# A change to a kernel

A Trainium2 kernel in raw Bass. Each change is traced through the code before it is run; then its result is given, and at the end why.

## The inputs

From the reference program:

~~~python
kernel_name = 'mk_decoder_preln_d2_seqx_r8_3a7bba'
~~~

The reference program's inputs, by name, type and shape:

~~~text
x: float32 [8, 256, 256]
ctx_2048: float32 [8, 1601, 256]
mask_BxS2_ik0: int32 [8, 1601]
L0_attn_rope_cache: float32 [512, 128]
L0_attn_position_ids: int32 [1, 512]
L0_attn_W_qkvz: float32 [256, 12288]
L0_attn_W_ba: float32 [256, 64]
L0_attn_conv_w: float32 [8192, 4]
L0_attn_dt_bias: float32 [32]
L0_attn_A_log: float32 [32]
L0_attn_norm_w: float32 [128]
L0_attn_W_out: float32 [4096, 256]
L0_xattn_Wq: float32 [256, 256]
L0_xattn_bq: float32 [256]
L0_xattn_Wk: float32 [256, 256]
L0_xattn_bk: float32 [256]
L0_xattn_Wv: float32 [256, 256]
L0_xattn_bv: float32 [256]
L0_xattn_Wo: float32 [256, 256]
L0_xattn_bo: float32 [256]
L0_xattn_ln_gamma: float32 [256]
L0_xattn_ln_beta: float32 [256]
L0_xattn_residual_scale: float32 []
L0_ffn_Wr: float32 [256, 8]
L0_ffn_Wg: float32 [8, 256, 256]
L0_ffn_Wu: float32 [8, 256, 256]
L0_ffn_Wd: float32 [8, 256, 256]
L1_attn_q1_w: float32 [256, 256]
L1_attn_k1_w: float32 [256, 256]
L1_attn_q2_w: float32 [256, 256]
L1_attn_k2_w: float32 [256, 256]
L1_attn_v_w: float32 [256, 256]
L1_attn_o_w: float32 [256, 256]
L1_attn_lambda_param: float32 [16]
L1_xattn_W_qkv: float32 [768, 256]
L1_xattn_W_o: float32 [256, 256]
L1_xattn_beta_q: float32 []
L1_xattn_beta_k: float32 []
L1_xattn_gate: float32 []
L1_xattn_log_tau: float32 []
L1_ffn_router_logits: float32 [256, 8]
L1_ffn_gating_einsum: float32 [8, 2, 256, 256]
L1_ffn_linear: float32 [8, 256, 256]
L1_ffn_per_expert_scale: float32 [8]
L1_ffn_router_scale: float32 [256]
~~~

## The kernel

This version passes the check below. Parts that the changes do not touch are left out, as marked.

~~~python
from contextlib import ExitStack, contextmanager
import concourse.bass as bass
import numpy as np
from concourse import mybir
P = 128
B, T, D = 8, 256, 256
TILES = B * T // P
KT = D // P
E, FF = 8, 256
LN_EPS = 1e-5
F32 = mybir.dt.float32
BF16 = mybir.dt.bfloat16
# ... lines 13 to 21 left out
    def sem(name):
        taken.append(nc.alloc_semaphore(name=name))
        return taken[-1]
    c["sem"] = sem
# ... lines 26 to 28 left out
def constants(nc, c, sb, sem):
    c["ident"] = sb("ident", [P, P], F32)
# ... lines 31 to 34 left out
    ident, ones, mhalf, zrow = c["ident"], c["ones"], c["mhalf"], c["zrow"]
    with nc.Block() as block:
        @block.gpsimd
        def _(pool):
            pool.memset(ident[:, :], 0.0).then_inc(const_set, 1)
# ... lines 40 to 43 left out
            pool.affine_select(out=ident[:, :], in_=ident[:, :], compare_op=ALU.not_equal, fill=1.0, base=0,
# ... lines 45 to 60 left out
def layer_norm(nc, name, c, x_sb, xnT, extra=None, ssq=None, w_scale=None):
    n_ex = extra[0].shape[2] if extra else 0
    with ExitStack() as ctx:
        sb = lambda n, s, d=F32: ctx.enter_context(nc.sbuf_tensor(f"{name}_{n}", s, d))
        ps = lambda n, s, d=F32: ctx.enter_context(nc.psum_tensor(f"{name}_{n}", s, d))
        sem = lambda n: c["sem"](f"{name}_{n}")
# ... lines 67 to 87 left out
        with nc.Block() as block:
# ... lines 89 to 124 left out
            def _(pool):
                pool.wait_ge(mean_var_done, TILES)
                pool.tensor_scalar(vare[:, :], mv[:, :, 1], LN_EPS, None, ALU.add).then_inc(vare_done, 1)
# ... lines 128 to 130 left out
            def _(pe):
# ... lines 132 to 135 left out
                with pe.Fori(0, TILES // 2) as i:
                    for s in range(2):
                        pe.wait_ge(xn_done, 2 * i + s + 1)
                        pe.wait_ge(xT_copied, 4 * i)
                        for k in range(KT):
                            mm = pe.transpose(ps_t[s][:, k * P:(k + 1) * P], xn[:, s, k * P:(k + 1) * P],
                                              c["ident"][:, :])
# ... lines 143 to 152 left out
            def _(act):
                with act.Fori(0, TILES // 2) as i:
                    for s in range(2):
# ... lines 156 to 158 left out
                        act.copy(xT[:, s, :], ps_t[s][:, :]).then_inc(xT_copied, 1)
                        act.copy(xnT[:, :, bass.ds((2 * i + s) * P, P)],
                                 ps_t[s][:, :].rearrange("p (k t) -> p k t", k=KT)).then_inc(xT_copied, 1)
def router(nc, name, c, logits, wc, ssq=None, expert_scale=None):
    with ExitStack() as ctx:
        sb = lambda n, s, d=F32: ctx.enter_context(nc.sbuf_tensor(f"{name}_{n}", s, d))
        sem = lambda n: c["sem"](f"{name}_{n}")
# ... lines 166 to 171 left out
        before = sb("before", [P, E, E])
# ... lines 173 to 179 left out
        with nc.Block() as block:
# ... lines 181 to 185 left out
            def _(pool):
# ... lines 187 to 190 left out
                if ssq is not None:
                    pool.tensor_scalar(rs[:, :], ssq[:, :], 1e-6, None, ALU.add).then_inc(mask_set, 1)
# ... lines 193 to 199 left out
            def _(dve):
# ... lines 201 to 212 left out
                after(dve.tensor_reduce(mx[:, :], lg[:, :, :], AX.X, ALU.max))
# ... lines 214 to 224 left out
                after(dve.tensor_reduce(rank[:, :, :], ge[:, :, :, :], AX.X, ALU.add))
                after(dve.scalar_tensor_tensor(out=wc[:, :, :], in0=rank[:, :, :], scalar=2.0, in1=pe_[:, :, :],
                                               op0=ALU.is_lt, op1=ALU.mult))
                after(dve.tensor_reduce(den[:, :], wc[:, :, :], AX.X, ALU.add))
# ... lines 229 to 235 left out
def experts(nc, name, c, x_sb, xnT, wc, w_gu, w_dn, func):
    U = 4
    with ExitStack() as ctx:
        sb = lambda n, s, d=F32: ctx.enter_context(nc.sbuf_tensor(f"{name}_{n}", s, d))
        ps = lambda n, s, d=F32: ctx.enter_context(nc.psum_tensor(f"{name}_{n}", s, d))
        sem = lambda n: c["sem"](f"{name}_{n}")
# ... lines 242 to 254 left out
        with nc.Block() as block:
# ... lines 256 to 268 left out
            def _(pe):
                pe.wait_ge(w_loaded, 32 * E)
                with pe.Fori(0, TILES // 2) as i:
                    for s in range(2):
# ... lines 273 to 276 left out
                        with pe.Fori(0, E // U) as j:
# ... lines 278 to 284 left out
                            def turn(u):
                                pe.wait_ge(h_done, n0 + u + 3)
                                pe.wait_ge(hT_done, n0 + u)
                                for k in range(KT):
                                    mm = pe.transpose(ps_h[u % 2][:, k * P:(k + 1) * P], h[:, u % 2, k * P:(k + 1) * P],
                                                      c["ident"][:, :])
# ... lines 291 to 311 left out
            def _(act):
                act.sem_inc(hT_done, 1)
                with act.Fori(0, TILES // 2) as i:
                    for s in range(2):
                        with act.Fori(0, E // U) as j:
# ... lines 317 to 321 left out
                            def copy_hT(u):
                                act.wait_ge(h_turned, n0 + u + 1)
                                act.wait_ge(down_done, n0 + u - 1 if u >= 1 else n0)
                                act.copy(hT[:, u % 2, :], ps_h[u % 2][:, 0:FF]).then_inc(hT_done, 1)
# ... lines 326 to 333 left out
            def _(dve):
                dve.sem_inc(h_done, 2)
                with dve.Fori(0, TILES // 2) as i:
                    for s in range(2):
# ... lines 338 to 347 left out
                        dve.tensor_tensor(x_sb[:, 2 * i + s, :], ps_o[s][:, 0:D], x_sb[:, 2 * i + s, :],
                                          ALU.add).then_inc(x_added, 1)
# ... lines 350 to 367 left out
VH = HV // G
CH = T // P
LEVELS = 7
# ... lines 371 to 373 left out
def gdn_gates(nc, name, c, ba, ins, gates, gc_rows):
    with ExitStack() as ctx:
        sb = lambda n, s, d=F32: ctx.enter_context(nc.sbuf_tensor(f"{name}_{n}", s, d))
        ps = lambda n, s, d=F32: ctx.enter_context(nc.psum_tensor(f"{name}_{n}", s, d))
        sem = lambda n: c["sem"](f"{name}_{n}")
# ... lines 379 to 391 left out
        with nc.Block() as block:
# ... lines 393 to 420 left out
            def _(pe):
# ... lines 422 to 426 left out
                for a in range(4):
                    mm = pe.transpose(ps_r[:, a * P:(a + 1) * P], gc[:, 4 * a:4 * a + 4, :].rearrange("p t h -> p (t h)"),
                                      c["ident"][:, :])
                mm.then_inc(pe_step, 1)
            @block.vector
            def _(dve):
                dve.wait_ge(loaded, 32)
                dve.tensor_tensor(u[:, :, :], ba[:, :, HV:2 * HV], per_head(dtb), ALU.add).then_inc(dve_step, 1)
# ... lines 435 to 440 left out
                dve.tensor_tensor(g[:, :, :], g[:, :, :], au[:, :, :], ALU.add).then_inc(dve_step, 1)
# ... lines 442 to 454 left out
def gdn_main(nc, name, c, x_sb, xnT, ins, gates, gc_rows):
    with ExitStack() as ctx:
        sb = lambda n, s, d=F32: ctx.enter_context(nc.sbuf_tensor(f"{name}_{n}", s, d))
        ps = lambda n, s, d=F32: ctx.enter_context(nc.psum_tensor(f"{name}_{n}", s, d))
        sem = lambda n: c["sem"](f"{name}_{n}")
        beta, gc, eg, beg, kd = (gates[n] for n in ("beta", "gc", "eg", "beg", "kd"))
        ident = c["ident"]
        wq = sb("wq", [P, 2, KT, 3, 512])
        wz, wo = sb("wz", [P, 2, KT, 512]), sb("wo", [P, 2, VH, D])
# ... lines 464 to 466 left out
        neg_mask = sb("neg_mask", [P, LEVELS, 64])
        neg_mask0 = sb("neg_mask0", [P, P])
        eps_t, qk_scale = sb("eps_t", [P, CH, 4]), sb("qk_scale", [P, CH, 4])
        xb = sb("xb", [P, 2, KT, T])
# ... lines 471 to 478 left out
        X, XT = sb("X", [P, CH, VH, P]), sb("XT", [P, CH, VH, P])
        Y = sb("Y", [P, LEVELS - 1, CH, VH, P])
        sq = sb("sq", [P, CH, 512])
        ssq, r = sb("ssq", [P, CH, 4]), sb("r", [P, CH, 4])
        nrm = sb("nrm", [P, CH, 4, P])
        qkT = sb("qkT", [P, CH, 4, P])
        kdk = sb("kdk", [P, VH, P])
        vb = sb("vb", [P, CH, VH, P])
        vn = sb("vn", [P, CH, VH, P])
        S = sb("S", [P, VH, P])
        t1 = sb("t1", [P, VH, P])
        sz = sb("sz", [P, CH, VH, P])
        og = X
        oss, orr = sb("oss", [P, CH, VH]), sb("orr", [P, CH, VH])
        ogT = nrm
        PJ = [ps(f"PJ{k}", [P, 512]) for k in range(2)]
        IY = [ps(f"IY{k}", [P, 512]) for k in range(2)]
        IX = [ps(f"IX{k}", [P, 512]) for k in range(2)]
        GB = [ps(f"GB{k}", [P, 512]) for k in range(2)]
        const_loaded, const_set, w_ready = sem("const_loaded"), sem("const_set"), sem("w_ready")
        wq_loaded, wzo_loaded, wo_scaled = sem("wq_loaded"), sem("wzo_loaded"), sem("wo_scaled")
        gcb_loaded = [sem(f"gcb_loaded{k}") for k in range(2)]
        x_loaded = [sem(f"x_loaded{k}") for k in range(2)]
# ... lines 502 to 515 stand in the diff
        M_done, A_done, X0_step, Y_masked, kdk_done, r1_step, sz_done = (
            sem("M_done"), sem("A_done"), sem("X0_step"), sem("Y_masked"), sem("kdk_done"), sem("r1_step"), sem("sz_done"))
        og_step, oss_done, orr_step, orr_done, ogn_done, x_added, zeroed = (
            sem("og_step"), sem("oss_done"), sem("orr_step"), sem("orr_done"), sem("ogn_done"), sem("x_added"), sem("zeroed"))
        heads4 = lambda t, cc: t[:, cc, :, :].rearrange("p u n -> p (u n)")
        cols = lambda bank: bank[:, :].rearrange("p (u n) -> p u n", u=4)
        def channels(bank, m):
            return bank[:, :].rearrange("p (k h w n) -> p k h w n", k=2, h=2, w=2)[:, m // 2, :, m % 2, :]
        def blocks(t, cc, l, odd):
            return t[:, cc, :, :].rearrange("p u (n w b) -> p u n w b", w=2, b=1 << l)[:, :, :, odd, :]
        def split(bank, l, odd):
            return bank[:, :].rearrange("p (u n w b) -> p u n w b", u=VH, w=2, b=1 << l)[:, :, :, odd, :]
        def packed(bank_half, l):
            return bank_half.rearrange("p (u n b) -> p u n b", u=VH, b=1 << l)
        def run(eng, one):
            with eng.Fori(0, NG) as g:
                with eng.Fori(0, B // 2 - 1) as h:
                    one(g * B + h * 2, g, h * 2, 0, g * (B // 2) + h, g, h * 2 + 1, False)
                    one(g * B + h * 2 + 1, g, h * 2 + 1, 1, g * (B // 2) + h, g, h * 2 + 2, False)
                one(g * B + B - 2, g, B - 2, 0, g * (B // 2) + B // 2 - 1, g, B - 1, False)
                one(g * B + B - 1, g, B - 1, 1, g * (B // 2) + B // 2 - 1, g + 1, 0, True)
        NL = LEVELS - 1
        with nc.Block() as block:
            @block.sync
            def _(sp):
                def load_x(b1, g1, s1):
                    sp.dma_start(xb[:, s1, :, :], xnT[:, :, bass.ds(b1 * T, T)]).then_inc(x_loaded[s1], 16)
                    sp.dma_start(xt[:, s1, :, :], xnT[:, :, bass.ds(b1 * T + (g1 % 2) * P, P)]).then_inc(x_loaded[s1], 16)
                def load_weights(g1):
                    sp.dma_start(wq[:, g1 % 2, :, :, :], ins["gdn_wq"][g1]).then_inc(wq_loaded, 16)
                    sp.dma_start(wz[:, g1 % 2, :, :], ins["gdn_wz"][g1]).then_inc(wzo_loaded, 16)
                    sp.dma_start(wo[:, g1 % 2, :, :], ins["gdn_wo"][g1]).then_inc(wzo_loaded, 16)
# ... lines 548 to 553 left out
                def one(i, g, b, s, pair, gn, bn, last):
# ... lines 555 to 559 left out
                    sp.wait_ge(z_done, i * 2)
# ... lines 561 to 570 left out
                sp.wait_ge(wzo_loaded, 32 * (NG + 1))
                sp.wait_ge(x_loaded[0], 32 * (1 + NG * (B // 2)))
            @block.gpsimd
            def _(pool):
# ... lines 575 to 585 left out
                pool.memset(Y[:, :, :, :, :], 0.0).then_inc(zeroed, 1)
                pool.wait_ge(const_set, 7)
                pool.wait_ge(const_loaded, 64)
                def one(i, g, b, s, pair, gn, bn, last):
# ... lines 590 to 592 left out
                    for cc in range(CH):
                        gci = gc[:, b * 2 + cc, bass.ds(g * VH, VH)].unsqueeze(2)
                        for t, m in ((dl, mask_lo), (du, mask_up)):
# ... lines 596 to 599 left out
                            pool.tensor_tensor(t[:, cc, :, :], t[:, cc, :, :], bcast(m[:, :].unsqueeze(1), [P, VH, P]),
                                               ALU.add).then_inc(decayed, 1)
                    pool.wait_ge(ssq_done, i * 2 + 2)
                    pool.tensor_tensor(ssq[:, :, :], ssq[:, :, :], eps_t[:, :, :], ALU.add).then_inc(r_step, 1)
# ... lines 604 to 614 left out
                    for cc in range(CH):
                        pool.wait_ge(M_done, i * 2 + cc + 1)
                        pool.tensor_tensor(X[:, cc, :, :], dl[:, cc, :, :], bcast(neg_mask0[:, :].unsqueeze(1), [P, VH, P]),
                                           ALU.mult).then_inc(X0_step, 1)
                        pool.wait_ge(X0_step, i * 4 + 2 * cc + 1)
                        pool.tensor_tensor(X[:, cc, :, :], X[:, cc, :, :], bcast(ident[:, :].unsqueeze(1), [P, VH, P]),
                                           ALU.add).then_inc(X0_step, 1)
                    for cc in range(CH):
                        pool.wait_ge(oss_done, i * 2 + cc + 1)
                        pool.tensor_tensor(oss[:, cc, :], oss[:, cc, :], eps_t[:, cc, :], ALU.add).then_inc(orr_step, 1)
# ... lines 625 to 633 left out
            def _(pe):
                def proj(i1, g1, s1, k):
                    if k >= 2:
                        pe.wait_ge(raw_copied, i1 * 4 + k - 1)
                    for kt in range(KT):
                        lhs = xt[:, s1, kt, :] if k < 2 else xb[:, s1, kt, (k - 2) * P:(k - 1) * P]
                        mm = pe.matmul(PJ[k % 2][:, :], lhs, wq[:, g1 % 2, kt, min(k, 2), :],
                                       start=(kt == 0), stop=(kt == KT - 1))
# ... lines 642 to 644 left out
                for k in range(4):
                    proj(0, 0, 0, k)
                pe.wait_ge(const_loaded, 64)
                pe.wait_ge(zeroed, 2)
                def one(i, g, b, s, pair, gn, bn, last):
                    i1, s1 = i + 1, 1 - s
                    def turn_qk(cc):
                        pe.wait_ge(conv_done, i * 4 + 2)
                        pe.wait_ge(vn_copied, i * 2)
                        pe.wait_ge(ogT_copied, i * 2)
                        for m in range(4):
                            mm = pe.transpose(channels(GB[cc], m), qkv[:, s, m, cc * P:(cc + 1) * P], ident[:, :])
                        mm.then_inc(qk_turned, 1)
                    def turn_v(cc):
                        pe.wait_ge(conv_done, i * 4 + 4)
                        pe.wait_ge(x_added, i)
                        for m in range(4):
                            mm = pe.transpose(channels(IX[cc], m), qkv[:, s, 4 + m, cc * P:(cc + 1) * P], ident[:, :])
                        mm.then_inc(v_turned, 1)
                    def turn_back(cc):
                        pe.wait_ge(nrm_done, i * 2 + cc + 1)
# ... lines 666 to 671 stand in the diff
                        pe.wait_ge(wq_loaded, (g + 2) * 16)
                    pe.wait_ge(x_loaded[s1], (pair + 1) * 32 if s1 else (pair + 2) * 32)
                    pe.wait_ge(raw_copied, i * 4 + 4)
                    pe.wait_ge(sz_done, i * 2)
                    proj(i1, gn, s1, 0)
                    turn_v(0)
                    turn_v(1)
                    proj(i1, gn, s1, 1)
                    turn_back(0)
                    turn_back(1)
                    proj(i1, gn, s1, 2)
                    pe.wait_ge(qkT_copied, i * 2 + 2)
                    pe.wait_ge(og_step, i * 3)
                    for n, (bank, m0, done) in enumerate(((IY[0], 2, kk_done), (IY[1], 0, qk_done))):
                        for cc in range(CH):
                            for kh in range(2):
                                mm = pe.matmul(bank[:, (2 * cc + kh) * P:(2 * cc + kh + 1) * P], qkT[:, cc, 2 + kh, :],
                                               qkT[:, cc, m0 + kh, :], start=True, stop=True)
                        mm.then_inc(done, 1)
                    proj(i1, gn, s1, 3)
                    for cc in range(CH):
                        pe.wait_ge(X0_step, i * 4 + 2 * cc + 2)
                        pe.wait_ge(A_done, i * 2 + 2)
                        for u in range(VH):
                            mm = pe.transpose(IY[cc][:, u * P:(u + 1) * P], X[:, cc, u, :], ident[:, :])
# ... lines 697 to 703 stand in the diff
                                               blocks(XT, cc, l, 1)[:, u, :, :], start=True, stop=True)
                            mm.then_inc(y_done, 1)
# ... lines 706 to 736 stand in the diff
                    pe.wait_ge(kdk_done, i + 1)
# ... lines 738 to 744 stand in the diff
                    four(GB[0], lambda u: XT[:, 1, u, :], lambda u: vb[:, 1, u, :]).then_inc(vn_done, 1)
                    pe.wait_ge(vn_copied, i * 2 + 2)
                    four(IY[1], lambda u: du[:, 1, u, :], lambda u: vn[:, 1, u, :]).then_inc(o_done, 1)
                    for cc, bank in enumerate((GB[1], IX[0])):
                        pe.wait_ge(ogn_done, i * 2 + cc + 1)
                        for u in range(VH):
                            mm = pe.transpose(bank[:, u * P:(u + 1) * P], og[:, cc, u, :], ident[:, :])
                        mm.then_inc(og_turned, 1)
                    for cc in range(CH):
                        pe.wait_ge(ogT_copied, i * 2 + cc + 1)
                        pe.wait_ge(og_step, i * 3 + 3)
                        pe.wait_ge(wo_scaled, g + 1)
                        for u in range(VH):
                            mm = pe.matmul(IX[1][:, cc * D:(cc + 1) * D], ogT[:, cc, u, :], wo[:, g % 2, u, :],
                                           start=(u == 0), stop=(u == VH - 1))
                    mm.then_inc(out_done, 1)
                run(pe, one)
            @block.scalar
            def _(act):
                def copy_raw(i1, k):
                    act.wait_ge(proj_done, i1 * 4 + k + 1)
                    act.copy(raw[:, 2 * k:2 * k + 2, TAPS - 1:], PJ[k % 2][:, :].rearrange("p (m t) -> p m t", m=2)
                             ).then_inc(raw_copied, 1)
                def tanh(i1, k):
                    act.wait_ge(conv_step, i1 * 32 + 8 * k + 8)
                    act.wait_ge(conv_done, i1 * 4 + k)
                    act.activation(th[:, :, :], cv[:, 2 * k:2 * k + 2, :], ACT.Tanh).then_inc(tanh_done, 1)
                act.wait_ge(zeroed, 2)
                for k in range(4):
                    copy_raw(0, k)
                for k in range(4):
                    tanh(0, k)
                def one(i, g, b, s, pair, gn, bn, last):
                    i1 = i + 1
                    for cc in range(CH):
                        act.wait_ge(qk_turned, i * 2 + cc + 1)
                        act.activation(sq[:, cc, :], GB[cc][:, :], ACT.Square).then_inc(squared, 1)
                    copy_raw(i1, 0)
                    for n, (t, cc) in enumerate(((dl, 0), (du, 0), (dl, 1), (du, 1))):
                        act.wait_ge(decayed, i * 4 + n + 1)
                        act.activation(heads4(t, cc), heads4(t, cc), ACT.Exp,
                                       scale=(-1.0 if t is dl else 1.0)).then_inc(exped, 1)
                        if n == 0:
                            copy_raw(i1, 1)
                    for cc in range(CH):
                        act.wait_ge(back_turned, i * 2 + cc + 1)
                        act.copy(qkT[:, cc, :, :].rearrange("p m n -> p (m n)"), GB[cc][:, :]).then_inc(qkT_copied, 1)
                    copy_raw(i1, 2)
# ... lines 793 to 814 stand in the diff
                        act.wait_ge(og_step, i * 3 + (1 if cc == 0 else 3))
                        act.activation(sq[:, cc, :], heads4(og, cc), ACT.Square, scale=float(DH) ** -0.5
                                       ).then_inc(og_squared, 1)
                    for cc, bank in enumerate((GB[1], IX[0])):
                        act.wait_ge(og_turned, i * 2 + cc + 1)
                        act.copy(heads4(ogT, cc), bank[:, :]).then_inc(ogT_copied, 1)
                run(act, one)
            @block.vector
            def _(dve):
                def conv_tap(i1, g1, k, j, m):
                    t = 2 * k + m
                    n = 8 * k + 2 * (TAPS - 1 - j) + m
                    w = cw[:, g1, t, j:j + 1]
                    if j == TAPS - 1:
                        if m == 0:
                            dve.wait_ge(raw_copied, i1 * 4 + k + 1)
                        dve.tensor_scalar(cv[:, t, :], raw[:, t, j:j + T], w, None, ALU.mult).then_inc(conv_step, 1)
                    else:
                        dve.wait_ge(conv_step, i1 * 32 + n - 1)
                        dve.scalar_tensor_tensor(out=cv[:, t, :], in0=raw[:, t, j:j + T], scalar=w, in1=cv[:, t, :],
                                                 op0=ALU.mult, op1=ALU.add).then_inc(conv_step, 1)
                def conv_end(i1, k, s1):
                    dve.wait_ge(tanh_done, i1 * 4 + k + 1)
                    dve.scalar_tensor_tensor(out=qkv[:, s1, 2 * k:2 * k + 2, :], in0=th[:, :, :], scalar=1.0,
                                             in1=cv[:, 2 * k:2 * k + 2, :], op0=ALU.add, op1=ALU.mult).then_inc(conv_done, 1)
                def conv_pieces(i1, g1, s1):
                    pieces = []
                    for k in range(4):
                        for j in range(TAPS - 1, -1, -1):
                            for m in range(2):
                                pieces.append((conv_tap, i1, g1, k, j, m))
                        pieces.append((conv_end, i1, k, s1))
                    order = []
                    for k in range(4):
                        taps = pieces[9 * k:9 * k + 8]
                        order += taps[:4] + ([pieces[9 * k - 1]] if k else []) + taps[4:]
                    return order + [pieces[35]]
# ... lines 852 to 856 left out
                def one(i, g, b, s, pair, gn, bn, last):
                    i1, s1 = i + 1, 1 - s
                    bt = lambda t, cc: t[:, b * 2 + cc, bass.ds(g * VH, VH)]
                    for cc in range(CH):
                        dve.wait_ge(squared, i * 2 + cc + 1)
                        dve.tensor_reduce(ssq[:, cc, :], sq[:, cc, :].rearrange("p (m n) -> p m n", m=4), AX.X,
                                          ALU.add).then_inc(ssq_done, 1)
                    for cc in range(CH):
                        dve.wait_ge(v_turned, i * 2 + cc + 1)
                        dve.wait_ge(vn_done, i * 2)
                        dve.tensor_tensor(vb[:, cc, :, :], cols(IX[cc]), bcast(bt(beta, cc).unsqueeze(2), [P, VH, P]),
                                          ALU.mult).then_inc(vb_done, 1)
                    for cc in range(CH):
                        dve.wait_ge(r_done, i + 1)
                        dve.wait_ge(kdk_done, i)
                        dve.tensor_tensor(nrm[:, cc, :, :], cols(GB[cc]), bcast(r[:, cc, :].unsqueeze(2), [P, 4, P]),
                                          ALU.mult).then_inc(nrm_done, 1)
                    dve.wait_ge(kk_done, i + 1)
                    for cc in range(CH):
                        dve.wait_ge(exped, i * 4 + 2 * cc + 1)
                        for u in range(VH):
                            mm = dve.scalar_tensor_tensor(
                                out=dl[:, cc, u, :], in0=IY[0][:, (2 * cc + u // 2) * P:(2 * cc + u // 2 + 1) * P],
                                scalar=beta[:, b * 2 + cc, bass.ds(g * VH + u, 1)], in1=dl[:, cc, u, :],
                                op0=ALU.mult, op1=ALU.mult)
                        mm.then_inc(M_done, 1)
                    dve.wait_ge(qk_done, i + 1)
                    for cc in range(CH):
                        dve.wait_ge(exped, i * 4 + 2 * cc + 2)
                        dve.tensor_tensor(du[:, cc, :, :].rearrange("p (k w) n -> p k w n", k=2),
                                          bcast(cols(IY[1])[:, 2 * cc:2 * cc + 2, :].unsqueeze(2), [P, 2, 2, P]),
# ... lines 888 to 907 stand in the diff
                                             op0=ALU.mult, op1=ALU.mult).then_inc(og_step, 1)
                    dve.wait_ge(ks_done, i + 1)
                    dve.tensor_tensor(t1[:, :, :], cols(IX[0]), bcast(bt(beg, 1).unsqueeze(2), [P, VH, P]),
                                      ALU.mult).then_inc(r1_step, 1)
                    dve.wait_ge(r1_step, i * 2 + 1)
                    dve.tensor_tensor(vb[:, 1, :, :], vb[:, 1, :, :], t1[:, :, :], ALU.subtract).then_inc(r1_step, 1)
# ... lines 914 to 919 stand in the diff
                    dve.wait_ge(o_done, i * 2 + 2)
                    dve.wait_ge(og_step, i * 3 + 2)
                    dve.wait_ge(r1_step, i * 2 + 2)
                    dve.tensor_tensor(t1[:, :, :].rearrange("p u n -> p (u n)"), IY[1][:, :], heads4(og, 1),
                                      ALU.add).then_inc(w_ready, 1)
                    dve.wait_ge(w_ready, i + 2)
                    dve.scalar_tensor_tensor(out=og[:, 1, :, :], in0=t1[:, :, :], scalar=0.5, in1=sz[:, 1, :, :],
                                             op0=ALU.mult, op1=ALU.mult).then_inc(og_step, 1)
                    dve.wait_ge(og_squared, i * 2 + 2)
                    dve.tensor_reduce(oss[:, 1, :], sq[:, 1, :].rearrange("p (m n) -> p m n", m=4), AX.X,
                                      ALU.add).then_inc(oss_done, 1)
                    for cc in range(CH):
                        dve.wait_ge(orr_done, i * 2 + cc + 1)
                        dve.wait_ge(og_step, i * 3 + 3)
                        dve.tensor_tensor(og[:, cc, :, :], og[:, cc, :, :], bcast(orr[:, cc, :].unsqueeze(2), [P, VH, P]),
                                          ALU.mult).then_inc(ogn_done, 1)
                    dve.wait_ge(out_done, i + 1)
                    xs = x_sb[:, bass.ds(b * 2, 2), :]
                    dve.tensor_tensor(xs, IX[1][:, :].rearrange("p (c d) -> p c d", c=CH), xs, ALU.add).then_inc(x_added, 1)
                def scale_wo(g):
                    dve.wait_ge(wzo_loaded, (g + 1) * 32)
# ... lines 941 to 960 left out
def gdn_layouts(a):
# ... lines 962 to 982 left out
    m = np.zeros((P, LEVELS, 64), np.float32)
    for l in range(LEVELS):
# ... lines 985 to 1006 left out
def stack_q(nc, name, c, xnT, w_dram, b_dram, q_parts):
    NC = B * T // 512
    with ExitStack() as ctx:
        sb = lambda n, s, d=F32: ctx.enter_context(nc.sbuf_tensor(f"{name}_{n}", s, d))
        ps = lambda n, s, d=F32: ctx.enter_context(nc.psum_tensor(f"{name}_{n}", s, d))
        sem = lambda n: c["sem"](f"{name}_{n}")
# ... lines 1013 to 1017 left out
        bank = [ps(f"bank{m}", [P, 512]) for m in range(2)]
# ... lines 1019 to 1021 left out
        with nc.Block() as block:
# ... lines 1023 to 1035 left out
            def _(pe):
                pe.wait_ge(loaded, 16 if b_dram is None else 32)
                with pe.Fori(0, NC) as n:
                    for m in range(KT):
                        pe.wait_ge(qf_done, n * KT)
                        for kt in range(KT):
                            mm = pe.matmul(bank[m][:, :], w[:, kt, m * P:(m + 1) * P],
                                           xnT[:, kt, bass.ds(n * 512, 512)], start=(kt == 0), stop=(kt == KT - 1))
                        mm.then_inc(q_done, 1)
            @block.vector
            def _(dve):
                dve.wait_ge(loaded, 16 if b_dram is None else 32)
                with dve.Fori(0, NC) as n:
                    for m in range(KT):
# ... lines 1050 to 1052 left out
                        else:
                            dve.tensor_scalar(qf[:, :], bank[m][:, :], bias[:, m:m + 1], None, ALU.add).then_inc(qf_done, 1)
# ... lines 1055 to 1059 left out
def xattn0(nc, name, c, x_sb, ins):
# ... lines 1061 to 1066 left out
    with ExitStack() as ctx:
        sb = lambda n, s, d=F32: ctx.enter_context(nc.sbuf_tensor(f"{name}_{n}", s, d))
        ps = lambda n, s, d=F32: ctx.enter_context(nc.psum_tensor(f"{name}_{n}", s, d))
        sem = lambda n: c["sem"](f"{name}_{n}")
# ... lines 1071 to 1118 left out
        assert max(AT) < NU
# ... lines 1120 to 1132 left out
        with nc.Block() as block:
# ... lines 1134 to 1176 left out
            def _(pool):
# ... lines 1178 to 1180 left out
                def one(b, s, pair, more):
                    pool.wait_ge(ln_done, b + 1)
                    pool.tensor_tensor(rstd[:, :], mv[:, :, 1], eps_t[:, :], ALU.add).then_inc(rstd_step, 1)
# ... lines 1184 to 1187 left out
            def _(pe):
                def piece(b1, k):
# ... lines 1190 to 1196 left out
                    if kind == "k":
                        for kt in range(KT):
                            mm = pe.matmul(bank[:, 0:w], wk[:, kt, what * P:(what + 1) * P], ctxc[:, n % 2, kt, 0:w],
                                           start=(kt == 0), stop=(kt == KT - 1))
                    else:
                        for a, j in enumerate(what):
                            r = rows_of(j)
                            for kt in range(KT):
                                mm = pe.matmul(bank[0:r, a * D:(a + 1) * D], ctxc[:, n % 2, kt, j * P - k0:j * P - k0 + r],
                                               wv[:, kt, :], start=(kt == 0), stop=(kt == KT - 1))
# ... lines 1207 to 1210 left out
                def one(b, s, pair, more):
# ... lines 1212 to 1252 left out
                    for t in range(CH):
                        for kt in range(KT):
                            mm = pe.transpose(bank[:, t * D + kt * P:t * D + (kt + 1) * P], av[:, t, kt * P:(kt + 1) * P],
                                              c["ident"][:, :])
                    mm.then_inc(av_turned, 1)
                    pe.wait_ge(avT_copied, b + 1)
                    for t in range(CH):
                        for kt in range(KT):
                            mm = pe.matmul(KV[1][:, t * D:(t + 1) * D], avT[:, t, kt * P:(kt + 1) * P], wo[:, kt, :],
                                           start=(kt == 0), stop=(kt == KT - 1))
# ... lines 1263 to 1278 left out
            def _(dve):
# ... lines 1280 to 1283 left out
                dve.tensor_scalar(off[:, :, :], off[:, :, :], -CLIP, None, ALU.add).then_inc(prep, 1)
# ... lines 1285 to 1287 left out
                def take(b1, s1, k):
# ... lines 1289 to 1292 left out
                    if kind == "k":
                        nk = b1 * NK + kcount[k]
                        dve.wait_ge(parts_stored, (b1 * len(CHUNKS) + n) * 16)
                        dve.tensor_scalar(kf[:, 0:w], bank[:, 0:w], bk[:, what:what + 1], None, ALU.add).then_inc(kv_taken, 1)
# ... lines 1297 to 1300 left out
                    else:
                        for a, j in enumerate(what):
                            r = rows_of(j)
                            mm = dve.tensor_tensor(vv[0:r, s1, j, :, 0:HD],
                                                   bank[0:r, a * D:(a + 1) * D].rearrange("p (h d) -> p h d", d=HD),
                                                   bv[0:r, :].rearrange("p (h d) -> p h d", d=HD), ALU.add)
# ... lines 1307 to 1309 left out
                def one(b, s, pair, more):
# ... lines 1311 to 1330 left out
                    dve.tensor_scalar(tot[:, :, :], tot[:, :, :], 1e-8, None, ALU.add).then_inc(n_step, 1)
# ... lines 1332 to 1347 left out
                    dve.tensor_tensor(dt_[:, :, :], KV[1][:, :].rearrange("p (t d) -> p t d", t=CH),
                                      bcast(bo[:, :].unsqueeze(1), [P, CH, D]), ALU.add).then_inc(d_step, 1)
# ... lines 1350 to 1356 left out
                    dve.tensor_tensor(xg[:, :, :], x_sb[:, bass.ds(b * 2, 2), :], bcast(lbeta[:, :].unsqueeze(1), [P, CH, D]),
                                      ALU.add).then_inc(xg_step, 1)
# ... lines 1359 to 1370 left out
                    dve.tensor_tensor(x_sb[:, bass.ds(b * 2, 2), :], xg[:, :, :], dt_[:, :, :], ALU.add).then_inc(x_added, 1)
# ... lines 1372 to 1401 left out
def attn1_main(nc, name, c, x_sb, vx, ins, parts):
    with ExitStack() as ctx:
        sb = lambda n, s, d=F32: ctx.enter_context(nc.sbuf_tensor(f"{name}_{n}", s, d))
        ps = lambda n, s, d=F32: ctx.enter_context(nc.psum_tensor(f"{name}_{n}", s, d))
        sem = lambda n: c["sem"](f"{name}_{n}")
# ... lines 1407 to 1435 left out
        with nc.Block() as block:
# ... lines 1437 to 1456 left out
            def _(pe):
                pe.wait_ge(loaded, 32)
                def one(b, s, pair):
# ... lines 1460 to 1468 left out
                    def turn(u):
# ... lines 1470 to 1473 left out
                        for k in range(4):
                            for kt in range(CH):
                                mm = pe.transpose(TR[:, k, kt * P:(kt + 1) * P], es[:, u % 2, k, kt * P:(kt + 1) * P],
                                                  c["ident"][:, :])
                        mm.then_inc(turned, 1)
                    def values(u):
# ... lines 1480 to 1488 left out
                        for k in range(4):
                            hh = quad * 4 + k
                            for kt in range(CH):
                                mm = pe.matmul(PV[g % 2][:, hh * 17:hh * 17 + 17], pT[:, u % 2, k, kt * P:(kt + 1) * P],
                                               vb[:, s, kt, hh, :], start=False, stop=False, skip_group_check=True)
# ... lines 1494 to 1507 left out
                    for t in range(CH):
                        for kt in range(KT):
                            mm = pe.transpose(TR[:, t, kt * P:(kt + 1) * P], res[:, t, kt * P:(kt + 1) * P],
                                              c["ident"][:, :])
                    mm.then_inc(res_turned, 1)
                    pe.wait_ge(resT_copied, b + 1)
                    for t in range(CH):
                        for kt in range(KT):
                            mm = pe.matmul(TR[:, 2 + t, :], resT[:, t, kt * P:(kt + 1) * P], wo[:, kt, :],
                                           start=(kt == 0), stop=(kt == KT - 1))
# ... lines 1518 to 1520 left out
            def _(act):
                def one(b, s, pair):
# ... lines 1523 to 1525 left out
                    def copy_pT(u):
                        act.wait_ge(turned, b * NU + u + 1)
                        act.wait_ge(used, b * NU + u - 1 if u else b * NU)
                        act.copy(pT[:, u % 2, :, :], TR[:, :, :]).then_inc(pT_copied, 1)
# ... lines 1530 to 1535 left out
                    act.copy(resT[:, :, :], TR[:, 0:2, :]).then_inc(resT_copied, 1)
                run(act, one)
            @block.vector
            def _(dve):
# ... lines 1540 to 1544 left out
                def one(b, s, pair):
                    def shift(u):
                        dve.wait_ge(scored, b * NU + u + 1)
                        dve.tensor_reduce(mx[:, u % 2, :], SC[u % 2][:, :, :], AX.X, ALU.max).then_inc(maxed, 1)
# ... lines 1549 to 1552 left out
                    def take(g):
# ... lines 1554 to 1567 left out
                        if a:
                            dve.tensor_tensor(res[:, t, :], res[:, t, :], tmp[:, :], ALU.add).then_inc(res_done, 2)
# ... lines 1570 to 1579 left out
                    dve.tensor_tensor(xs, TR[:, 2:4, :], xs, ALU.add).then_inc(x_added, 1)
# ... lines 1581 to 1591 left out
def xattn1(nc, name, c, x_sb, ins):
    with ExitStack() as ctx:
        sb = lambda n, s, d=F32: ctx.enter_context(nc.sbuf_tensor(f"{name}_{n}", s, d))
        ps = lambda n, s, d=F32: ctx.enter_context(nc.psum_tensor(f"{name}_{n}", s, d))
        sem = lambda n: c["sem"](f"{name}_{n}")
# ... lines 1597 to 1625 left out
        CH = T // P
# ... lines 1627 to 1635 left out
        with nc.Block() as block:
# ... lines 1637 to 1657 left out
            def _(pe):
                def queries(b, s):
                    pe.wait_ge(q_ready, b)
                    for m in range(KT):
                        for kt in range(KT):
                            mm = pe.matmul(QB[:, m * T:(m + 1) * T], wq[:, kt, m * P:(m + 1) * P],
                                           xnT[:, kt, bass.ds(b * T, T)], start=(kt == 0), stop=(kt == KT - 1))
# ... lines 1665 to 1672 left out
                def turn(b, s, t, g):
                    i = b * CH + t
                    pe.wait_ge(attT_copied, i * NG_ + g - 1 if g else i * NG_)
                    for a, j in enumerate(GROUPS[g]):
                        r = rows_of(j)
                        mm = pe.transpose(TB[g % 2][0:r, a * P:(a + 1) * P], att[:, t, j * P:j * P + r], c["ident"][:, :])
# ... lines 1679 to 1693 left out
                def one(b, s, pair, more):
                    for t in range(CH):
# ... lines 1696 to 1711 left out
                        for k in range(KT):
                            mm = pe.transpose(OB[:, D + k * P:D + (k + 1) * P], o_sb[:, k * P:(k + 1) * P], c["ident"][:, :])
# ... lines 1714 to 1720 left out
            def _(act):
# ... lines 1722 to 1728 left out
                def scores(b, t):
                    i = b * CH + t
                    for n, (k0, w) in enumerate(CHUNKS):
                        act.wait_ge(scored, i * NCH + n + 1)
                        act.copy(s_sb[:, t, k0:k0 + w], SC[n][:, 0:w]).then_inc(s_copied, 1)
# ... lines 1734 to 1736 left out
                def one(b, s, pair, more):
                    for t in range(CH):
# ... lines 1739 to 1748 left out
                        for g, tiles in enumerate(GROUPS):
# ... lines 1750 to 1754 left out
                            act.copy(attT[0:r, tiles[0]:tiles[0] + n, :],
# ... lines 1756 to 1760 left out
                        act.copy(oT[:, :], OB[:, D:2 * D]).then_inc(oT_copied, 1)
                run(act, one)
            @block.vector
            def _(dve):
# ... lines 1765 to 1768 left out
                dve.scalar_tensor_tensor(out=mixed[:, :], in0=dbeta[:, :], scalar=alpha[:, 0:1], in1=scal[:, 1:2],
                                         op0=ALU.mult, op1=ALU.add).then_inc(coef_step, 1)
# ... lines 1771 to 1793 left out
                def one(b, s, pair, more):
                    for t in range(CH):
# ... lines 1796 to 1810 left out
                        dve.tensor_tensor(x_sb[:, i, :], OB[:, 0:D], x_sb[:, i, :], ALU.add).then_inc(x_added, 1)
# ... lines 1812 to 1823 left out
        sem = lambda n: c["sem"](n)
# ... lines 1825 to 1869 left out
~~~

## The check

Each version is built for the chip and then run in the instruction-level simulator with its race detector on. The run must end, and the outputs must be finite and agree with the reference within bounds. A version can fail by a data race, a semaphore race, a deadlock, NaN or inf, wrong values, a read of memory that it has not written, or a refusal by the build. The simulator fills memory that was never written with NaN and refuses most reads of bytes that still belong to an earlier tile. The race detector takes semaphore waits and drains, with what follows from them, as order. Queue order serves between TensorE's matmuls and transposes, except in the row-tile case below; on another engine it does not order a compute instruction's write after an earlier compute instruction's read, whatever the distance. It also counts as data races, when nothing orders them, two engines on one PSUM bank and 32-partition quadrant, reads included; two matmuls from different row tiles of one tiling mode into one bank and quadrant; and two Pool instructions in which different Q7 cores both read or both write the same 16 partitions, the cores being counted from each operand's start partition. A wait on an engine's compute instruction covers its earlier compute instructions. Most reads of SBUF or PSUM bytes last written under another tensor's name are refused, padding included.

## Change 1, to the kernel above

~~~diff
--- before.py
+++ after.py
@@ -502,14 +502,15 @@
         decayed, diffs = sem("decayed"), sem("diffs")
         proj_done, z_done, qk_turned, v_turned, back_turned = (
             sem("proj_done"), sem("z_done"), sem("qk_turned"), sem("v_turned"), sem("back_turned"))
-        kk_done, qk_done, x0_turned, y_done, xx_done = (
-            sem("kk_done"), sem("qk_done"), sem("x0_turned"), sem("y_done"), sem("xx_done"))
+        kk_done, qk_done, x0_turned, y_done, dxt_done, dx_done = (
+            sem("kk_done"), sem("qk_done"), sem("x0_turned"), sem("y_done"), sem("dxt_done"), sem("dx_done"))
+        xt_merged, x_merged = sem("xt_merged"), sem("x_merged")
         vn_done, s_done, ks_done, qs_done, o_done, og_turned, out_done = (
             sem("vn_done"), sem("s_done"), sem("ks_done"), sem("qs_done"), sem("o_done"), sem("og_turned"), sem("out_done"))
         raw_copied, tanh_done, squared, qkT_copied, exped = (
             sem("raw_copied"), sem("tanh_done"), sem("squared"), sem("qkT_copied"), sem("exped"))
-        xt_copied, x_copied, vn_copied, S_copied, ztanh_done, og_squared, ogT_copied = (
-            sem("xt_copied"), sem("x_copied"), sem("vn_copied"), sem("S_copied"), sem("ztanh_done"),
+        x0t_copied, vn_copied, S_copied, ztanh_done, og_squared, ogT_copied = (
+            sem("x0t_copied"), sem("vn_copied"), sem("S_copied"), sem("ztanh_done"),
             sem("og_squared"), sem("ogT_copied"))
         conv_step, conv_done, ssq_done, r_step, r_done, nrm_done, vb_done = (
             sem("conv_step"), sem("conv_done"), sem("ssq_done"), sem("r_step"), sem("r_done"), sem("nrm_done"), sem("vb_done"))
@@ -666,6 +667,14 @@
                         for m in range(4):
                             mm = pe.transpose(GB[cc][:, m * P:(m + 1) * P], nrm[:, cc, m, :], ident[:, :])
                         mm.then_inc(back_turned, 1)
+                    def z(cc):
+                        if cc == 0:
+                            pe.wait_ge(wzo_loaded, (g + 1) * 32)
+                        pe.wait_ge(raw_copied, i * 4 + 4 + 3 + cc)
+                        for kt in range(KT):
+                            mm = pe.matmul(PJ[cc][:, :], xb[:, s, kt, cc * P:(cc + 1) * P], wz[:, g % 2, kt, :],
+                                           start=(kt == 0), stop=(kt == KT - 1))
+                        mm.then_inc(z_done, 1)
                     turn_qk(0)
                     turn_qk(1)
                     if last:
@@ -697,7 +706,10 @@
                         mm.then_inc(x0_turned, 1)
                     for l in range(1, LEVELS):
                         for cc in range(CH):
-                            pe.wait_ge(xt_copied, i * (2 * LEVELS) + 2 * (l - 1) + cc + 1)
+                            if l == 1:
+                                pe.wait_ge(x0t_copied, i * 2 + cc + 1)
+                            else:
+                                pe.wait_ge(xt_merged, i * (2 * NL) + 2 * (l - 2) + cc + 1)
                             for u in range(VH):
                                 mm = pe.matmul(IY[cc][:, u * 64:(u + 1) * 64].rearrange("p (n b) -> p n b", b=1 << l),
                                                dl[:, cc, u, :],
@@ -706,31 +718,26 @@
                         for cc in range(CH):
                             pe.wait_ge(Y_masked, i * (2 * NL) + 2 * (l - 1) + cc + 1)
                             if l > 1:
-                                pe.wait_ge(x_copied, i * (2 * (NL - 1)) + 2 * (l - 2) + cc + 1)
+                                pe.wait_ge(x_merged, i * (2 * (NL - 1)) + 2 * (l - 2) + cc + 1)
                             for u in range(VH):
-                                pe.matmul(IX[cc][:, u * P:(u + 1) * P], X[:, cc, u, :], ident[:, :], is_transpose=True,
-                                          start=True, stop=False)
-                                mm = pe.matmul(split(IX[cc], l, 1)[:, u, :, :], X[:, cc, u, :],
-                                               blocks(Y[:, l - 1, :, :, :], cc, l, 1)[:, u, :, :], start=False, stop=True)
+                                mm = pe.matmul(IX[cc][:, u * 64:(u + 1) * 64].rearrange("p (n b) -> p n b", b=1 << l),
+                                               X[:, cc, u, :], blocks(Y[:, l - 1, :, :, :], cc, l, 1)[:, u, :, :],
+                                               start=True, stop=True)
+                            mm.then_inc(dxt_done, 1)
                             if l < LEVELS - 1:
                                 for u in range(VH):
-                                    pe.matmul(GB[cc][:, u * P:(u + 1) * P], XT[:, cc, u, :], ident[:, :],
-                                              is_transpose=True, start=True, stop=False)
-                                    mm = pe.matmul(split(GB[cc], l, 0)[:, u, :, :], Y[:, l - 1, cc, u, :],
-                                                   blocks(X, cc, l, 0)[:, u, :, :], start=False, stop=True)
-                            mm.then_inc(xx_done, 1)
-                    pe.wait_ge(wzo_loaded, (g + 1) * 32)
-                    for cc in range(CH):
-                        pe.wait_ge(raw_copied, i * 4 + 4 + 3 + cc)
-                        for kt in range(KT):
-                            mm = pe.matmul(PJ[cc][:, :], xb[:, s, kt, cc * P:(cc + 1) * P], wz[:, g % 2, kt, :],
-                                           start=(kt == 0), stop=(kt == KT - 1))
-                        mm.then_inc(z_done, 1)
+                                    mm = pe.matmul(GB[cc][:, u * 64:(u + 1) * 64].rearrange(
+                                                       "p (n b) -> p n b", b=1 << l),
+                                                   Y[:, l - 1, cc, u, :], blocks(X, cc, l, 0)[:, u, :, :],
+                                                   start=True, stop=True)
+                                mm.then_inc(dx_done, 1)
+                        if l in (1, 2):
+                            z(l - 1)
                     def four(bank, lhs, rhs, start=True, stop=True):
                         for u in range(VH):
                             mm = pe.matmul(bank[:, u * P:(u + 1) * P], lhs(u), rhs(u), start=start, stop=stop)
                         return mm
-                    pe.wait_ge(xt_copied, i * (2 * LEVELS) + 2 * NL + 1)
+                    pe.wait_ge(xt_merged, i * (2 * NL) + 2 * (NL - 1) + 1)
                     pe.wait_ge(vb_done, i * 2 + 2)
                     four(GB[0], lambda u: XT[:, 0, u, :], lambda u: vb[:, 0, u, :]).then_inc(vn_done, 1)
                     pe.wait_ge(vn_copied, i * 2 + 1)
@@ -738,7 +745,7 @@
                     four(GB[1], lambda u: kdk[:, u, :], lambda u: vn[:, 0, u, :]).then_inc(s_done, 1)
                     four(IY[0], lambda u: du[:, 0, u, :], lambda u: vn[:, 0, u, :]).then_inc(o_done, 1)
                     pe.wait_ge(S_copied, i + 1)
-                    pe.wait_ge(xt_copied, (i + 1) * (2 * LEVELS))
+                    pe.wait_ge(xt_merged, (i + 1) * (2 * NL))
                     four(IX[0], lambda u: qkT[:, 1, 2 + u // 2, :], lambda u: S[:, u, :]).then_inc(ks_done, 1)
                     four(IX[1], lambda u: qkT[:, 1, u // 2, :], lambda u: S[:, u, :]).then_inc(qs_done, 1)
                     pe.wait_ge(r1_step, i * 2 + 2)
@@ -793,22 +800,17 @@
                     copy_raw(i1, 3)
                     for cc in range(CH):
                         act.wait_ge(x0_turned, i * 2 + cc + 1)
-                        act.copy(heads4(XT, cc), IY[cc][:, :]).then_inc(xt_copied, 1)
-                    for l in range(1, LEVELS):
-                        for cc in range(CH):
-                            act.wait_ge(xx_done, i * (2 * NL) + 2 * (l - 1) + cc + 1)
-                            act.copy(blocks(XT, cc, l, 1), split(IX[cc], l, 1)).then_inc(xt_copied, 1)
-                            if l < LEVELS - 1:
-                                act.copy(blocks(X, cc, l, 0), split(GB[cc], l, 0)).then_inc(x_copied, 1)
-                        if l >= 2 and l - 2 < 4:
-                            tanh(i1, l - 2)
+                        act.copy(heads4(XT, cc), IY[cc][:, :]).then_inc(x0t_copied, 1)
                     for cc in range(CH):
+                        tanh(i1, cc)
                         act.wait_ge(z_done, i * 2 + cc + 1)
                         act.activation(heads4(sz, cc), PJ[cc][:, :], ACT.Tanh, scale=0.5).then_inc(ztanh_done, 1)
+                    tanh(i1, 2)
                     act.wait_ge(vn_done, i * 2 + 1)
                     act.copy(heads4(vn, 0), GB[0][:, :]).then_inc(vn_copied, 1)
                     act.wait_ge(s_done, i + 1)
                     act.copy(S[:, :, :].rearrange("p u n -> p (u n)"), GB[1][:, :]).then_inc(S_copied, 1)
+                    tanh(i1, 3)
                     act.wait_ge(vn_done, i * 2 + 2)
                     act.copy(heads4(vn, 1), GB[0][:, :]).then_inc(vn_copied, 1)
                     for cc in range(CH):
@@ -888,20 +890,33 @@
                                           du[:, cc, :, :].rearrange("p (k w) n -> p k w n", k=2), ALU.mult
                                           ).then_inc(A_done, 1)
                     pieces = conv_pieces(i1, gn, s1)
+                    def some_pieces(n):
+                        for _ in range(n):
+                            f, *a = pieces.pop(0)
+                            f(*a)
                     for l in range(1, LEVELS):
                         for cc in range(CH):
                             dve.wait_ge(y_done, i * (2 * NL) + 2 * (l - 1) + cc + 1)
                             dve.tensor_tensor(blocks(Y[:, l - 1, :, :, :], cc, l, 1), packed(IY[cc][:, 0:256], l),
                                               bcast(neg_mask[:, l, :].rearrange("p (n b) -> p n b", b=1 << l).unsqueeze(1),
                                                     [P, VH, 64 >> l, 1 << l]), ALU.mult).then_inc(Y_masked, 1)
-                            for _ in range(3):
-                                f, *a = pieces.pop(0)
-                                f(*a)
-                    assert not pieces
-                    for cc in range(CH):
-                        dve.wait_ge(ztanh_done, i * 2 + cc + 1)
-                        dve.scalar_tensor_tensor(out=heads4(sz, cc), in0=heads4(sz, cc), scalar=1.0, in1=PJ[cc][:, :],
-                                                 op0=ALU.add, op1=ALU.mult).then_inc(sz_done, 1)
+                            some_pieces(2)
+                        for cc in range(CH):
+                            dve.wait_ge(dxt_done, i * (2 * NL) + 2 * (l - 1) + cc + 1)
+                            dve.tensor_tensor(blocks(XT, cc, l, 1), packed(IX[cc][:, 0:256], l), blocks(XT, cc, l, 1),
+                                              ALU.add).then_inc(xt_merged, 1)
+                            if l < LEVELS - 1:
+                                dve.wait_ge(dx_done, i * (2 * (NL - 1)) + 2 * (l - 1) + cc + 1)
+                                dve.tensor_tensor(blocks(X, cc, l, 0), packed(GB[cc][:, 0:256], l),
+                                                  blocks(X, cc, l, 0), ALU.add).then_inc(x_merged, 1)
+                            if cc == 0:
+                                some_pieces(1)
+                        if l == LEVELS - 2:
+                            for cc in range(CH):
+                                dve.wait_ge(ztanh_done, i * 2 + cc + 1)
+                                dve.scalar_tensor_tensor(out=heads4(sz, cc), in0=heads4(sz, cc), scalar=1.0,
+                                                         in1=PJ[cc][:, :], op0=ALU.add, op1=ALU.mult).then_inc(sz_done, 1)
+                    some_pieces(5)
                     dve.wait_ge(o_done, i * 2 + 1)
                     dve.wait_ge(sz_done, i * 2 + 1)
                     dve.scalar_tensor_tensor(out=heads4(og, 0), in0=IY[0][:, :], scalar=0.5, in1=heads4(sz, 0),
@@ -914,6 +929,8 @@
                     dve.wait_ge(qs_done, i + 1)
                     dve.tensor_tensor(og[:, 1, :, :], cols(IX[1]), bcast(bt(eg, 1).unsqueeze(2), [P, VH, P]),
                                       ALU.mult).then_inc(og_step, 1)
+                    some_pieces(1)
+                    assert not pieces
                     dve.wait_ge(og_squared, i * 2 + 1)
                     dve.tensor_reduce(oss[:, 0, :], sq[:, 0, :].rearrange("p (m n) -> p m n", m=4), AX.X,
                                       ALU.add).then_inc(oss_done, 1)
~~~

### Trace

1. The diff, hunk by hunk.
- Semaphores: `xx_done`, `xt_copied`, `x_copied` go; `dxt_done`, `dx_done`, `xt_merged`, `x_merged`, `x0t_copied` come.
- PE: new `z(cc)` writes `PJ[cc]`, increments `z_done`.
- PE: the Y matmul into `IY[cc]` waits on `x0t_copied` (l=1) or `xt_merged`.
- PE: transposes dropped; packed deltas go to `IX[cc][:, 0:256]` and `GB[cc][:, 0:256]`; `z(0)` follows level 1, `z(1)` level 2.
- PE: two later waits move to `xt_merged`.
- ACT: level copies removed; order becomes tanh 0, ztanh 0, tanh 1, ztanh 1, tanh 2, vn0, S, tanh 3.
- DVE: adds into `XT` and `X`, conv pieces redistributed, `sz` moved to l=5.
- DVE: the last piece follows the `qs_done` multiply.

2. Counts, with NL=6. `x0t_copied` rises 2 per trip, `xt_merged` and `dxt_done` 12, `dx_done` and `x_merged` 10. For i=0: l=2, cc=0 waits `xt_merged`>=1, the l=1, cc=0 add; l=6, cc=1 waits 10, the l=5, cc=1 add. After the loop `2 * (NL - 1) + 1` = 11 is the l=6, cc=0 add and 12 the last. `x_merged` at l=6, cc=1 waits 10. For i=5, l=2, cc=0: 61 and 51, each the first add of that trip. Pieces: 5 per level gives 30, plus 5, plus 1 is 36, the length of the list, so `assert not pieces` holds.

3. Can ACT, DVE and PE wait in a ring? `order` holds: k0 taps at 0-7, k1 taps at 8-11 and 13-16 with end0 at 12, k2 at 17-20 and 22-25 with end1 at 21, k3 at 26-29 and 31-34 with end2 at 30, end3 at 35. Level l pops 5(l-1) to 5l-1.
- tanh 0 needs pieces 0-7, done at l=2. ztanh 0 needs `z(0)`, after level 1. end0 (12, l=3) is free.
- tanh 1 needs pieces 16 and 12, done at l=4. ztanh 1 needs `z(1)`. end1 (21) falls at l=5.
- `sz` at the end of l=5 needs both ztanh, already reachable at l=4.
- tanh 2 needs 25 (l=6) and `conv_done` from 21. end2 (30) follows the loop.
- vn0 needs `xt_merged` 11, issued before piece 30.
- tanh 3 needs 34 and 30, then end3 comes after `qs_done`, which needs `S_copied`, issued before tanh 3. The vn1 copy behind tanh 3 needs `r1_step`, which precedes end3.
No ring forms.

4. `PJ` and `z(cc)`. `raw_copied >= i * 4 + 4 + 3 + cc` is 7 and 8 for i=0: the copies of k=2 (`PJ[0]`) and k=3 (`PJ[1]`) for i1=1, both issued on ACT before the `XT` copy. ACT reads `PJ[cc]`, DVE reads it after `ztanh_done`, and the next projection waits `sz_done >= i * 2`. ACT's write of `sz` comes after `z_done`, which follows PE's `wait_ge(og_step, i * 3)`, covering the previous trip's DVE reads of `sz`. That closes it.

5. Are the values the same? The old code accumulated the delta on the transpose of `X`, which equals `XT`, and copied the odd column blocks. The new code adds the same delta to the odd blocks of `XT`, and likewise the even blocks of `X`. The packed view `(u n b)` with 64 columns per head matches the output view, 256 fp32 in one bank. Each matmul has `start=True, stop=True`; the Trainium skill's page "PSUM — Partial Sum Buffer" states that this flag clears status bits and leaves data, so heads u=0..2 survive. DVE takes one PSUM input and one SBUF input, which is legal.

6. Bank users. `IX[cc]` at l=1 was last read by DVE for `vb`, before `M_done` and thus before `Y_masked`, which PE waits on. At l>1 PE has already waited on `xt_merged` of level l-1, the last read of `IX[cc]`; `GB[cc]` is covered by `x_merged`. After the loop `GB[0]` is written behind `xt_merged` 11, later on DVE than the last `x_merged`. `IY[cc]` at l=2 is overwritten after `xt_merged` of l=1, which follows the mask read of the same cc.

7. The adds. The `XT` add at level l waits `dxt_done`, which on PE follows the Y matmul that read `XT` and the dx matmul of l-1; it also follows `xt_merged` of l-1, so the same-engine read after write is ordered. The `X` add waits `dx_done`, which follows both PE reads of `X[:, cc]` and `x_merged` of l-1. At l=1 the ACT copy of `XT` is ordered through `x0t_copied` and `y_done`.

8. Moved conv pieces. end2 reads `th` before tanh 3 overwrites it: `act.wait_ge(conv_done, i1 * 4 + k)`. tanh 0 of the next trip waits for end3 the same way, and `turn_v` waits `conv_done >= i * 4 + 4`.

9. Does the late end3 meet the next write of `cv[:, 6:8]` or `raw`? The first tap `dve.tensor_scalar(cv[:, t, :], ...)` waits `raw_copied` for k. For k=3 that follows `proj(i1, gn, s1, 3)`, behind `turn_v` and its wait on end3. For k=0, `proj(..., 0)` follows `turn_qk` and `conv_done >= i * 4 + 2`, covering end0 and all taps up to piece 21. `copy_raw` for k=2 and 3 follows `turn_v`. Both are ordered.

10. `og = X`: the write `out=heads4(og, 0)` waits `o_done >= i * 2 + 1`, which follows all PE reads of `X` and PE's wait on `x_merged`. The write of `og[:, 1]` waits `qs_done`, likewise. Pool's next write of `X` waits `M_done`, behind `kk_done`, which PE issues after the `og` transposes of the previous trip.

11. `sz[:, 1]` is now written earlier on DVE and read in the last `og` step. Only `sz_done >= i * 2 + 1` is waited there, but PE waited `xt_merged` 11, later on DVE than both `sz` writes, before `o_done`; the chain covers it. `GB[1]` for `s_done` and `IX[0]` for `ks_done` follow `xt_merged` 11 and 12.

12. Semaphore total grows by two names. The Trainium skill's overview page "Trainium Architecture — The Big Picture" gives 256 per NeuronCore; how many are held at once depends on lines left out, so no sum can be formed. `sp.wait_ge(z_done, i * 2)` keeps its count of 2 per trip; the loads around it are left out. `xb[:, s]` is now read earlier, never later. PE's `wzo_loaded >= (g + 1) * 32` now comes earlier in the trip; the ordering of the next weight load against it lies in the omitted SP lines, and an earlier wait has more instructions after it, so chains from it still hold.

13. Weighing. No count is off, no ring forms, and each bank handover has a wait. The riskiest new access is the in-place DVE add into `X`, which PE reads as both operands; `dve.wait_ge(dx_done, i * (2 * (NL - 1)) + 2 * (l - 1) + cc + 1)` closes it. The tight chain of tanh 3 and end3 closes because `S_copied` precedes tanh 3. The forecast is a pass, with the semaphore total and the omitted SP lines as the remaining uncertainty.

Verdict before the run: it passes the check (chance of passing: 80 in 100).

### Result

The version passed the check.

## Why change 1 passed

A near version failed with a data race:

~~~text
PsumBankConflict: PSUM bank conflict (core 0): DVE READ(gdn_m_IX0) and the earlier PE WRITE(gdn_m_IX0) both use PSUM bank 4, partitions 0-31, and nothing orders them: the earlier instruction is PE instruction #142 and engine DVE is only synchronized with PE instructions through #138.
Prior Instruction I-1149 :  PE Matmult out=[dt.float32@gdn_m_IX0_set+448:[[512, 128], [1, 64]]] in=[dt.float32@gdn_m_X_set+384:[[1024, 128], [4, 32], [1, 2]], dt.float32@gdn_m_Y_set+384:[[6144, 128], [1, 128]]] start_tensor_calc=True stop_tensor_calc=True tile_size=(128, 128) tile_position=(0, 0)  update:S[gdn_m_dx_done]++1
[cut]
~~~

From that version to this one:

~~~diff
--- before.py
+++ after.py
@@ -727,5 +727,5 @@
                             if l < LEVELS - 1:
                                 for u in range(VH):
-                                    mm = pe.matmul(IX[cc][:, 256 + u * 64:256 + (u + 1) * 64].rearrange(
+                                    mm = pe.matmul(GB[cc][:, u * 64:(u + 1) * 64].rearrange(
                                                        "p (n b) -> p n b", b=1 << l),
                                                    Y[:, l - 1, cc, u, :], blocks(X, cc, l, 0)[:, u, :, :],
@@ -908,5 +908,5 @@
                             if l < LEVELS - 1:
                                 dve.wait_ge(dx_done, i * (2 * (NL - 1)) + 2 * (l - 1) + cc + 1)
-                                dve.tensor_tensor(blocks(X, cc, l, 0), packed(IX[cc][:, 256:512], l),
+                                dve.tensor_tensor(blocks(X, cc, l, 0), packed(GB[cc][:, 0:256], l),
                                                   blocks(X, cc, l, 0), ALU.add).then_inc(x_merged, 1)
                             if cc == 0:
~~~

The tightest place is the split signal inside each level. PE increments `dxt_done` after the four matmuls into `IX[cc]` and then goes straight on to the four dx matmuls, while DVE, released by `dve.wait_ge(dxt_done, ...)`, reads `packed(IX[cc][:, 0:256], l)`. Nothing orders that read against the dx matmuls, so they must write another bank. The line `pe.matmul(GB[cc][:, u * 64:(u + 1) * 64]...)` does that, and DVE reads `GB[cc]` only after `dx_done`.

The near version wrote the dx results to `IX[cc][:, 256 + u * 64:256 + (u + 1) * 64]`. A `[P, 512]` fp32 tile is one 2 KiB bank. The message names a PE write at `gdn_m_IX0_set+448`, which is 256 + 3 * 64, the u=3 matmul carrying `dx_done`; DVE was synchronized only through #138, four instructions before #142, likely the matmul carrying `dxt_done`. The columns are disjoint, 0:256 against 256:512.

The rule, in the check and the message: two engines on one bank and quadrant need an order. The Trainium skill's page "PSUM — Partial Sum Buffer" states the same for trn2, disjoint columns included, with an error status and wrong reads. In the earlier kernel a single `xx_done` followed both matmul groups. A chip run: not run.

The trace in hindsight. The forecast was right. Steps 3, 6 and 7 decided it: no ring, and waits on each bank handover. The trace did not state the risk the near run exposed: the dx matmuls run unordered against DVE's read of `IX[cc]` after `dxt_done`, safe only because they write `GB[cc]`. Step 13 ranked the add into `X` as riskiest instead. Step 6 did not trace the l=1 write of `GB[cc]`, which `pe.wait_ge(qkT_copied, i * 2 + 2)` and `Y_masked` cover. Step 12 rested on left-out lines; the result settles that the semaphores fit the build and that the simulator found no race around the SP loads.

To carry over. When one completion semaphore after two matmul groups is split in two, check which PSUM bank the second group writes while the reader released by the first is running; different columns of the same bank and quadrant still conflict.
